# A change to a kernel

A Trainium2 kernel in raw Bass. Each change is traced through the code before it is run; then its result is given, and at the end why.

## The inputs

From the reference program:

~~~python
kernel_name = 'mk_adj_preln_d1_adj_r2_53883b'
_drawn_inputs = setup_inputs
def setup_inputs(seed: int=0):
    np.random.seed(seed)
    _w = jnp.asarray
    def _rec_inputs():
        import jax
        import jax.numpy as jnp
        _gk = jax.random.key(seed)
        x = 8.953e-05 + 1 * jax.random.normal(jax.random.fold_in(_gk, 1), (5000, 64), jnp.float32)
        _w = (1.0 + jnp.arange(5000, dtype=jnp.float32)) ** (-0.5)
        _w = _w / _w.mean()
        _pij = jnp.clip(0.0032 * _w[:, None] * _w[None, :], 0.0, 1.0)
        _a = jax.random.uniform(jax.random.fold_in(_gk, 2), (5000, 5000)) < _pij
        _a = jnp.logical_or(_a, jnp.eye(5000, dtype=bool))
        _af = _a.astype(jnp.float32)
        _af = _af * jax.random.uniform(jax.random.fold_in(_gk, 3), (5000, 5000), jnp.float32, 0.05, 1)
        adj = _af
        return (x, adj)
    x, adj = _rec_inputs()
    def _L0_gnn_setup():
        import jax, jax.numpy as jnp
        import numpy as np
        N = 5000
        F = 64
        H = 64
        EPS = 1e-07
        key = jax.random.key(seed)
        k1, k2, k3, k4, k5 = jax.random.split(key, 5)
        x = jax.random.normal(k1, (N, F), dtype=jnp.float32)
        adj_matrix = jax.random.uniform(k2, (N, N), dtype=jnp.float32)
        num_neighbors = jax.random.uniform(k3, (N,), dtype=jnp.float32)
        fc_w = jax.random.normal(k4, (H, 2 * F), dtype=jnp.float32) / np.sqrt(2 * F)
        fc_b = jax.random.normal(k5, (H,), dtype=jnp.float32) * 0.01
        return {'x': x, 'adj_matrix': adj_matrix, 'num_neighbors': num_neighbors, 'fc_w': fc_w, 'fc_b': fc_b}
    _L0_gnn_all = _L0_gnn_setup()
    _L0_gnn_in = {k: v for k, v in _L0_gnn_all.items() if k in ('num_neighbors', 'fc_w', 'fc_b')}
    del _L0_gnn_all
    return {'x': x, 'adj': adj, 'L0_gnn_num_neighbors': _L0_gnn_in['num_neighbors'], 'L0_gnn_fc_w': _L0_gnn_in['fc_w'], 'L0_gnn_fc_b': _L0_gnn_in['fc_b']}
def setup_inputs(seed=0):
    import zlib
    import numpy as np
    out = dict(_drawn_inputs(seed))
    spreads = {}
    factors = {}
    for name, (base, spread) in spreads.items():
        noise = np.random.default_rng([zlib.crc32(name.encode()), seed]).standard_normal(out[name].shape)
        drawn = base * np.exp(spread * noise) if base else spread * noise
        out[name] = jnp.asarray(drawn.astype(out[name].dtype))
    for name, factor in factors.items():
        out[name] = (out[name] * factor).astype(out[name].dtype)
    return out
~~~

## The kernel

This version passes the check below.

~~~python
from contextlib import ExitStack
import numpy as np
import concourse.bass as bass
from concourse import mybir
ALU = mybir.AluOpType
ACT = mybir.ActivationFunctionType
F32 = mybir.dt.float32
F32R = mybir.dt.float32r
AX_X = mybir.AxisListType.X
P = 128
BANK = 512
BANK_TILES = BANK // P
RAW = 6
SPLITS = RAW - 1
HALVES = 3
PEEL = 9
ROUND = 8
LN_EPS = 1e-5
DIV_EPS = 1e-7
def gnn_layer(nc, x, adj_t, num_neighbors, fc_t, fc_b, out):
    N, F = x.shape
    CH = N // P
    REM = N - CH * P
    TILES = CH + 1
    assert 0 < REM <= 32 and TILES % ROUND == 0 and (CH - PEEL) % RAW == 0 and 2 * F == P
    GROUPS = [(0, 16, 0), (16, 16, 4), (32, 8, 2)]
    G = len(GROUPS)
    assert sum(g[1] for g in GROUPS) == TILES
    WIDE = GROUPS[0][1] * P
    LOOPS = (CH - PEEL) // RAW
    def cols(g):
        t0, tiles, _ = GROUPS[g]
        return t0 * P, min(N, (t0 + tiles) * P) - t0 * P
    def banks(g):
        w = cols(g)[1]
        return [(GROUPS[g][2] + b, b * BANK, min(BANK, w - b * BANK)) for b in range(-(-w // BANK))]
    def split_index(q, s):
        return q * SPLITS + s
    def half_slot(s):
        return s % HALVES
    def half_slot_free(n, s):
        last = [s - d for d in range(1, RAW + 1) if (s - d) % RAW != SPLITS and half_slot((s - d) % RAW) == half_slot(s)][0]
        return n + (last - s) + 1
    with ExitStack() as ctx:
        def sb(name, shape, dt=F32):
            return ctx.enter_context(nc.sbuf_tensor(name, shape, dt))
        def sem(name):
            return ctx.enter_context(nc.semaphore(name))
        raw = [sb(f"raw{s}", [P, WIDE]) for s in range(RAW)]
        hi = [sb(f"hi{s}", [P, WIDE], F32R) for s in range(HALVES)]
        lo = [sb(f"lo{s}", [P, WIDE], F32R) for s in range(HALVES)]
        adj_rem = sb("adj_rem", [REM, WIDE])
        x_sb = sb("x_sb", [P, TILES, F])
        h_sb = sb("h_sb", [P, TILES, F])
        square = sb("square", [P, TILES, F])
        self_sb = sb("self_sb", [P, TILES, F])
        h_parts = sb("h_parts", [P, TILES, 2, F], F32R)
        w_split = [sb(f"w_split{s}", [P, 2 * F], F32R) for s in range(SPLITS)]
        w_plain = sb("w_plain", [P, 2 * F])
        w_rem = sb("w_rem", [REM, 2 * F])
        ht = [sb(f"ht{i}", [F + 1, ROUND * P]) for i in range(2)]
        sums = sb("sums", [P, WIDE])
        prod = sb("prod", [P, ROUND * F])
        w_self = sb("w_self", [F + 1, F])
        w_nbr = sb("w_nbr", [2 * F, F])
        nn = sb("nn", [P, TILES])
        rnn = sb("rnn", [P, TILES])
        ident = sb("ident", [P, P])
        mean = sb("mean", [P, TILES])
        var = sb("var", [P, TILES])
        std = sb("std", [P, TILES])
        rstd = sb("rstd", [P, TILES])
        psum = [ctx.enter_context(nc.psum_tensor(f"bank{b}", [P, BANK], F32)) for b in range(8)]
        T_BANKS, S_BANKS, Y_BANKS = (4, 5), (6, 7), (0, 1)
        x_cleared = sem("x_cleared")
        x_loaded = sem("x_loaded")
        nn_cleared = sem("nn_cleared")
        nn_loaded = sem("nn_loaded")
        weights_loaded = sem("weights_loaded")
        raw_loaded = [sem(f"raw_loaded{s}") for s in range(RAW)]
        rem_loaded = sem("rem_loaded")
        ln_dve = sem("ln_dve")
        ln_act = sem("ln_act")
        ident_cleared = sem("ident_cleared")
        ident_ready = sem("ident_ready")
        ones_ready = sem("ones_ready")
        h_hi_done = sem("h_hi_done")
        h_lo_done = sem("h_lo_done")
        plain_cleared = sem("plain_cleared")
        rem_ready = sem("rem_ready")
        staged = sem("staged")
        hi_done = sem("hi_done")
        lo_done = sem("lo_done")
        pe_done = sem("pe_done")
        rem_done = sem("rem_done")
        ht_transposed = sem("ht_transposed")
        ht_copied = sem("ht_copied")
        self_summed = sem("self_summed")
        self_copied = sem("self_copied")
        sums_copied = sem("sums_copied")
        y_ready = sem("y_ready")
        combine = sem("combine")
        out_ready = sem("out_ready")
        stored = sem("stored")
        rnn_chain = sem("rnn_chain")
        LN_STEPS = 7
        x_main = x[0:CH * P, :].rearrange("(p t) f -> p t f", t=CH)
        nn_main = num_neighbors[0:CH * P].rearrange("(p t) -> p t", t=CH)
        nn_rem = num_neighbors[CH * P:N].rearrange("(p t) -> p t", t=1)
        out_main = out[0:CH * P, :].rearrange("(p t) f -> p t f", t=CH)
        bias_row = fc_b.rearrange("(a f) -> a f", a=1)
        def bcast(v):
            return v.unsqueeze(2).to_broadcast([P, v.shape[1], F])
        def steps(eng, g, step, between=None):
            for c in range(PEEL):
                n = g * CH + c
                step(c, n, n // RAW, n % RAW)
                if between is not None:
                    between(c)
            with eng.Fori(0, LOOPS) as it:
                for j in range(RAW):
                    c0 = PEEL + j
                    n0 = g * CH + c0
                    step(it * RAW + c0, it * RAW + n0, it + n0 // RAW, n0 % RAW)
        def started(n, back):
            return not isinstance(n, int) or n >= back
        block = ctx.enter_context(nc.Block())
        @block.sync
        def _(sp):
            def load(g):
                c0, w = cols(g)
                def step(c, n, q, s):
                    if started(n, RAW):
                        if s < SPLITS:
                            sp.wait_ge(lo_done, split_index(q - 1, s) + 1)
                        else:
                            sp.wait_ge(pe_done, n - RAW + 1)
                    k0 = c * P
                    sp.dma_start(raw[s][:, 0:w], adj_t[bass.ds(k0, P), c0:c0 + w]).then_inc(raw_loaded[s], 16)
                return step
            def load_rem(g):
                c0, w = cols(g)
                if g:
                    sp.wait_ge(rem_done, g)
                sp.dma_start(adj_rem[:, 0:w], adj_t[CH * P:N, c0:c0 + w]).then_inc(rem_loaded, 16)
            def store(t0, t1):
                n_rows = min(t1, CH) - t0
                sp.dma_start(out_main[:, t0:t0 + n_rows, :], self_sb[:, t0:t0 + n_rows, :]).then_inc(stored, 16)
            sp.dma_start(x_sb[:, 0:CH, :], x_main).then_inc(x_loaded, 16)
            sp.wait_ge(x_cleared, 1)
            sp.dma_start(x_sb[0:REM, CH, :], x[CH * P:N, :]).then_inc(x_loaded, 16)
            for g in range(G):
                steps(sp, g, load(g), lambda c, g=g: load_rem(g) if c == PEEL - 1 else None)
                if g:
                    t0, tiles, _ = GROUPS[g - 1]
                    sp.wait_ge(out_ready, (t0 + tiles) // ROUND)
                    store(t0, t0 + tiles)
            t0, tiles, _ = GROUPS[G - 1]
            sp.wait_ge(out_ready, TILES // ROUND)
            store(t0, t0 + tiles)
            sp.dma_start(out[CH * P:N, :], self_sb[0:REM, CH, :]).then_inc(stored, 16)
            sp.wait_ge(stored, 16 * (G + 1))
        @block.gpsimd
        def _(pool):
            nc.gpsimd.memset(ident[:], 0.0).then_inc(ident_cleared, 1)
            pool.wait_ge(ident_cleared, 1)
            nc.gpsimd.affine_select(out=ident[:], in_=ident[:], compare_op=ALU.not_equal, fill=1.0, base=0,
                                    pattern=[[-1, P]], channel_multiplier=1).then_inc(ident_ready, 1)
            pool.wait_ge(plain_cleared, 2)
            pool.wait_ge(ln_dve, LN_STEPS)
            nc.gpsimd.tensor_copy(w_rem[:, 0:F], h_sb[0:REM, CH, :]).then_inc(rem_ready, 1)
            pool.wait_ge(h_hi_done, 1)
            pool.wait_ge(h_lo_done, 1)
            def step(c, n, q, s):
                if started(n, RAW):
                    pool.wait_ge(pe_done, n - RAW + 1)
                if s < SPLITS:
                    nc.gpsimd.tensor_copy(w_split[s][:].rearrange("p (a b f) -> p a b f", a=1, b=2),
                                          h_parts[:, bass.ds(c, 1), :, :]).then_inc(staged, 1)
                else:
                    nc.gpsimd.tensor_copy(w_plain[:, 0:F].rearrange("p (a f) -> p a f", a=1),
                                          h_sb[:, bass.ds(c, 1), :]).then_inc(staged, 1)
            for g in range(G):
                steps(pool, g, step)
        @block.scalar
        def _(act):
            act.wait_ge(nn_cleared, 1)
            act.dma_start(nn[:, 0:CH], nn_main).then_inc(nn_loaded, 16)
            act.dma_start(nn[0:REM, CH:TILES], nn_rem).then_inc(nn_loaded, 16)
            act.dma_start(w_self[0:F, :], fc_t[0:F, :]).then_inc(weights_loaded, 16)
            act.dma_start(w_self[F:F + 1, :], bias_row).then_inc(weights_loaded, 16)
            act.dma_start(w_nbr[0:F, :], fc_t[F:2 * F, :]).then_inc(weights_loaded, 16)
            act.dma_start(w_nbr[F:2 * F, :], fc_t[F:2 * F, :]).then_inc(weights_loaded, 16)
            def high(g):
                w = cols(g)[1]
                def step(c, n, q, s):
                    if s == SPLITS:
                        return
                    act.wait_ge(raw_loaded[s], 16 * q + 16)
                    free = half_slot_free(n, s)
                    if not isinstance(free, int) or free > 0:
                        act.wait_ge(pe_done, free)
                    nc.scalar.activation(hi[half_slot(s)][:, 0:w], raw[s][:, 0:w], ACT.Copy).then_inc(hi_done, 1)
                return step
            def ln_square():
                act.wait_ge(ln_dve, 2)
                nc.scalar.activation(square[:], h_sb[:], ACT.Square).then_inc(ln_act, 1)
            def ln_std():
                act.wait_ge(ln_dve, 4)
                nc.scalar.activation(std[:], var[:], ACT.Sqrt).then_inc(ln_act, 1)
            def split_h():
                act.wait_ge(ln_dve, LN_STEPS)
                nc.scalar.activation(h_parts[:, :, 0, :], h_sb[:], ACT.Copy).then_inc(h_hi_done, 1)
            def copy_ht(r):
                for i, b in enumerate(T_BANKS):
                    act.wait_ge(ht_transposed, 2 * r + i + 1)
                    if r >= 2 and i == 0:
                        act.wait_ge(self_summed, r - 1)
                    nc.scalar.activation(ht[r % 2][0:F, i * BANK:(i + 1) * BANK], psum[b][0:F, :],
                                         ACT.Copy).then_inc(ht_copied, 1)
            def copy_sums(g):
                act.wait_ge(rem_done, g + 1)
                if g:
                    act.wait_ge(y_ready, (GROUPS[g - 1][0] + GROUPS[g - 1][1]) // ROUND)
                for b, c0, w in banks(g):
                    nc.scalar.activation(sums[:, c0:c0 + w], psum[b][:, 0:w], ACT.Copy).then_inc(sums_copied, 1)
            for g in range(G):
                def between(c, g=g):
                    if g == 0 and c < HALVES:
                        (ln_square, ln_std, split_h)[c]()
                    if g == 0 and HALVES - 1 <= c < HALVES - 1 + TILES // ROUND:
                        copy_ht(c - HALVES + 1)
                    if g and c == 1:
                        copy_sums(g - 1)
                steps(act, g, high(g), between)
            copy_sums(G - 1)
        @block.vector
        def _(dve):
            nc.vector.memset(x_sb[:, CH, :], 0.0).then_inc(x_cleared, 1)
            nc.vector.memset(nn[:], 1.0).then_inc(nn_cleared, 1)
            for i in range(2):
                nc.vector.memset(ht[i][F:F + 1, :], 1.0).then_inc(ones_ready, 1)
            nc.vector.memset(w_plain[:], 0.0).then_inc(plain_cleared, 1)
            nc.vector.memset(w_rem[:], 0.0).then_inc(plain_cleared, 1)
            def low(g):
                w = cols(g)[1]
                def step(c, n, q, s):
                    if s == SPLITS:
                        return
                    dve.wait_ge(hi_done, split_index(q, s) + 1)
                    i = half_slot(s)
                    nc.vector.tensor_tensor(lo[i][:, 0:w], raw[s][:, 0:w], hi[i][:, 0:w].bitcast(F32),
                                            ALU.subtract).then_inc(lo_done, 1)
                return step
            def invert_neighbors():
                dve.wait_ge(nn_loaded, 32)
                nc.vector.tensor_scalar(nn[:], nn[:], DIV_EPS, None, ALU.add).then_inc(rnn_chain, 1)
                dve.wait_ge(rnn_chain, 2)
                nc.vector.reciprocal(rnn[:], nn[:]).then_inc(rnn_chain, 1)
            def center():
                dve.wait_ge(x_cleared, 1)
                dve.wait_ge(x_loaded, 32)
                nc.vector.tensor_reduce(mean[:], x_sb[:], AX_X, ALU.add).then_inc(rnn_chain, 1)
                dve.wait_ge(rnn_chain, 1)
                nc.vector.tensor_scalar(mean[:], mean[:], 1.0 / F, None, ALU.mult).then_inc(ln_dve, 1)
                dve.wait_ge(ln_dve, 1)
                nc.vector.tensor_tensor(h_sb[:], x_sb[:], bcast(mean[:]), ALU.subtract).then_inc(ln_dve, 1)
            def variance():
                dve.wait_ge(ln_act, 1)
                nc.vector.tensor_reduce(var[:], square[:], AX_X, ALU.add).then_inc(ln_dve, 1)
                dve.wait_ge(ln_dve, 3)
                nc.vector.tensor_scalar(var[:], var[:], 1.0 / F, LN_EPS, ALU.mult, ALU.add).then_inc(ln_dve, 1)
            def normalize():
                dve.wait_ge(ln_act, 2)
                nc.vector.reciprocal(rstd[:], std[:]).then_inc(ln_dve, 1)
                dve.wait_ge(ln_dve, 5)
                nc.vector.tensor_tensor(h_sb[:], h_sb[:], bcast(rstd[:]), ALU.mult).then_inc(ln_dve, 1)
                dve.wait_ge(ln_dve, 6)
                nc.vector.tensor_scalar(h_sb[:], h_sb[:], 0.0, None, ALU.max).then_inc(ln_dve, 1)
            def low_h():
                dve.wait_ge(h_hi_done, 1)
                nc.vector.tensor_tensor(h_parts[:, :, 1, :], h_sb[:], h_parts[:, :, 0, :].bitcast(F32),
                                        ALU.subtract).then_inc(h_lo_done, 1)
            def copy_self(r):
                dve.wait_ge(self_summed, r + 1)
                nc.vector.tensor_copy(self_sb[:, r * ROUND:(r + 1) * ROUND, :],
                                      psum[S_BANKS[r % 2]][:].rearrange("p (t f) -> p t f", f=F)).then_inc(self_copied, 1)
            def finish(r):
                t = slice(r * ROUND, (r + 1) * ROUND)
                p3 = prod[:].rearrange("p (t f) -> p t f", f=F)
                dve.wait_ge(y_ready, r + 1)
                if r == 0:
                    dve.wait_ge(rnn_chain, 3)
                nc.vector.tensor_tensor(p3, psum[Y_BANKS[r % 2]][:].rearrange("p (t f) -> p t f", f=F),
                                        bcast(rnn[:, t]), ALU.mult).then_inc(combine, 1)
                dve.wait_ge(combine, 2 * r + 1)
                dve.wait_ge(self_copied, TILES // ROUND)
                nc.vector.tensor_tensor(self_sb[:, t, :], p3, self_sb[:, t, :], ALU.add).then_inc(combine, 1)
                dve.wait_ge(combine, 2 * r + 2)
                nc.vector.scalar_tensor_tensor(self_sb[:, t, :], self_sb[:, t, :], 0.0, x_sb[:, t, :],
                                               ALU.max, ALU.add).then_inc(out_ready, 1)
            center()
            for g in range(G):
                def between(c, g=g):
                    if g == 0 and c == 0:
                        variance()
                    if g == 0 and c == 1:
                        normalize()
                    if g == 0 and c == 2:
                        low_h()
                    if g == 0 and 3 <= c < 3 + TILES // ROUND:
                        copy_self(c - 3)
                    if g == 0 and c == PEEL - 1:
                        invert_neighbors()
                    if g and c in (4, 6):
                        finish(GROUPS[g - 1][0] // ROUND + (c - 4) // 2)
                steps(dve, g, low(g), between)
            finish(GROUPS[G - 1][0] // ROUND)
        @block.tensor
        def _(pe):
            def transpose_h(r):
                for i in range(ROUND):
                    t = r * ROUND + i
                    b = T_BANKS[i // BANK_TILES]
                    if r and i == 0:
                        pe.wait_ge(ht_copied, 2 * r)
                    last = nc.tensor.transpose(psum[b][0:F, (i % BANK_TILES) * P:(i % BANK_TILES + 1) * P],
                                               h_sb[:, t, :], ident[:])
                    if i % BANK_TILES == BANK_TILES - 1:
                        last.then_inc(ht_transposed, 1)
            def self_part(r):
                pe.wait_ge(ht_copied, 2 * (r + 1))
                if r >= 2:
                    pe.wait_ge(self_copied, r - 1)
                for i in range(ROUND):
                    last = nc.tensor.matmul(psum[S_BANKS[r % 2]][:, i * F:(i + 1) * F],
                                            ht[r % 2][:, i * P:(i + 1) * P], w_self[:], start=True, stop=True)
                last.then_inc(self_summed, 1)
            def neighbor_part(r, g):
                i0 = r * ROUND - GROUPS[g][0]
                before = sum(len(banks(k)) for k in range(g))
                pe.wait_ge(sums_copied, before + min(len(banks(g)), -(-(i0 + ROUND) // BANK_TILES)))
                if r >= 2:
                    pe.wait_ge(combine, 2 * (r - 2) + 1)
                for i in range(ROUND):
                    last = nc.tensor.matmul(psum[Y_BANKS[r % 2]][:, i * F:(i + 1) * F],
                                            sums[:, (i0 + i) * P:(i0 + i + 1) * P], w_nbr[:], start=True, stop=True)
                last.then_inc(y_ready, 1)
            def remainder(g):
                pe.wait_ge(rem_loaded, 16 * (g + 1))
                for b, c0, w in banks(g):
                    last = nc.tensor.matmul(psum[b][:, 0:w], w_rem[:], adj_rem[:, c0:c0 + w], start=False, stop=True)
                last.then_inc(rem_done, 1)
            def multiply(g):
                def step(c, n, q, s):
                    first = isinstance(c, int) and c == 0
                    pe.wait_ge(staged, n + 1)
                    if s < SPLITS:
                        i = half_slot(s)
                        pe.wait_ge(hi_done, split_index(q, s) + 1)
                        for b, c0, w in banks(g):
                            nc.tensor.matmul(psum[b][:, 0:w], w_split[s][:], hi[i][:, c0:c0 + w],
                                             start=first, stop=False)
                        pe.wait_ge(lo_done, split_index(q, s) + 1)
                        for b, c0, w in banks(g):
                            last = nc.tensor.matmul(psum[b][:, 0:w], w_split[s][:], lo[i][:, c0:c0 + w],
                                                    start=False, stop=False)
                    else:
                        pe.wait_ge(raw_loaded[s], 16 * q + 16)
                        for b, c0, w in banks(g):
                            last = nc.tensor.matmul(psum[b][:, 0:w], w_plain[:], raw[s][:, c0:c0 + w],
                                                    start=first, stop=False)
                    last.then_inc(pe_done, 1)
                return step
            pe.wait_ge(ident_ready, 1)
            pe.wait_ge(ln_dve, LN_STEPS)
            transpose_h(0)
            pe.wait_ge(ones_ready, 2)
            pe.wait_ge(weights_loaded, 64)
            pe.wait_ge(rem_ready, 1)
            for g in range(G):
                if g == 1:
                    pe.wait_ge(self_copied, TILES // ROUND)
                if g == 2:
                    pe.wait_ge(sums_copied, len(banks(0)))
                def between(c, g=g):
                    if g == 0 and c < TILES // ROUND:
                        self_part(c)
                        if c + 1 < TILES // ROUND:
                            transpose_h(c + 1)
                    if g and c in (2, 4):
                        neighbor_part(GROUPS[g - 1][0] // ROUND + (c - 2) // 2, g - 1)
                steps(pe, g, multiply(g), between)
                remainder(g)
            neighbor_part(GROUPS[G - 1][0] // ROUND, G - 1)
def kernel(x, adj, L0_gnn_num_neighbors, L0_gnn_fc_w, L0_gnn_fc_b):
    import concourse.bacc as _bacc
    from concourse.bass_utils import run_bass_kernel_spmd as _run
    x = np.ascontiguousarray(x)
    n, f = x.shape
    whole = n // P * P
    order = np.concatenate([np.arange(whole).reshape(P, whole // P).T.ravel(), np.arange(whole, n)])
    arrays = {
        "x": x,
        "adj_t": np.ascontiguousarray(np.asarray(adj)[order][:, order].T),
        "num_neighbors": np.ascontiguousarray(L0_gnn_num_neighbors),
        "fc_t": np.ascontiguousarray(np.asarray(L0_gnn_fc_w).T),
        "fc_b": np.ascontiguousarray(L0_gnn_fc_b),
    }
    nc = _bacc.Bacc("TRN2", target_bir_lowering=False, num_devices=1)
    args = [nc.dram_tensor(k, v.shape, mybir.dt.from_np(v.dtype), kind="ExternalInput").ap() for k, v in arrays.items()]
    out = nc.dram_tensor("out", (n, f), F32, kind="ExternalOutput").ap()
    gnn_layer(nc, *args, out)
    r = _run(nc, [arrays], core_ids=[0])
    return r.results[0]["out"]
~~~

## The check

Each version is built for the chip and then run in the instruction-level simulator with its race detector on. The run must end, and the outputs must be finite and agree with the reference within bounds. A version can fail by a data race, a semaphore race, a deadlock, NaN or inf, wrong values, a read of memory that it has not written, or a refusal by the build. The simulator fills memory that was never written with NaN and refuses most reads of bytes that still belong to an earlier tile. The race detector takes semaphore waits and drains, with what follows from them, as order. Queue order serves between TensorE's matmuls and transposes, except in the row-tile case below; on another engine it does not order a compute instruction's write after an earlier compute instruction's read, whatever the distance. It also counts as data races, when nothing orders them, two engines on one PSUM bank and 32-partition quadrant, reads included; two matmuls from different row tiles of one tiling mode into one bank and quadrant; and two Pool instructions in which different Q7 cores both read or both write the same 16 partitions, the cores being counted from each operand's start partition. A wait on an engine's compute instruction covers its earlier compute instructions. Most reads of SBUF or PSUM bytes last written under another tensor's name are refused, padding included.

## Change 1, to the kernel above

~~~diff
--- before.py
+++ after.py
@@ -28,6 +28,8 @@
     assert sum(g[1] for g in GROUPS) == TILES
     WIDE = GROUPS[0][1] * P
     LOOPS = (CH - PEEL) // RAW
+    SELF_AT = 2
+    FINISH_AT = (5, 8)
     def cols(g):
         t0, tiles, _ = GROUPS[g]
         return t0 * P, min(N, (t0 + tiles) * P) - t0 * P
@@ -71,9 +73,9 @@
         std = sb("std", [P, TILES])
         rstd = sb("rstd", [P, TILES])
         psum = [ctx.enter_context(nc.psum_tensor(f"bank{b}", [P, BANK], F32)) for b in range(8)]
-        T_BANKS, S_BANKS, Y_BANKS = (4, 5), (6, 7), (0, 1)
+        T_BANKS, S_BANK, Y_BANK = (2, 3), 0, [1, 1, 0, 1, 0]
         x_cleared = sem("x_cleared")
-        x_loaded = sem("x_loaded")
+        x_loaded = [sem("x_loaded_first"), sem("x_loaded_rest")]
         nn_cleared = sem("nn_cleared")
         nn_loaded = sem("nn_loaded")
         weights_loaded = sem("weights_loaded")
@@ -103,7 +105,9 @@
         out_ready = sem("out_ready")
         stored = sem("stored")
         rnn_chain = sem("rnn_chain")
-        LN_STEPS = 7
+        table_loaded = sem("table_loaded")
+        LN_OPS = 8
+        PARTS = [(0, ROUND), (ROUND, TILES)]
         x_main = x[0:CH * P, :].rearrange("(p t) f -> p t f", t=CH)
         nn_main = num_neighbors[0:CH * P].rearrange("(p t) -> p t", t=CH)
         nn_rem = num_neighbors[CH * P:N].rearrange("(p t) -> p t", t=1)
@@ -146,9 +150,10 @@
             def store(t0, t1):
                 n_rows = min(t1, CH) - t0
                 sp.dma_start(out_main[:, t0:t0 + n_rows, :], self_sb[:, t0:t0 + n_rows, :]).then_inc(stored, 16)
-            sp.dma_start(x_sb[:, 0:CH, :], x_main).then_inc(x_loaded, 16)
+            sp.dma_start(x_sb[:, 0:ROUND, :], x_main[:, 0:ROUND, :]).then_inc(x_loaded[0], 16)
+            sp.dma_start(x_sb[:, ROUND:CH, :], x_main[:, ROUND:CH, :]).then_inc(x_loaded[1], 16)
             sp.wait_ge(x_cleared, 1)
-            sp.dma_start(x_sb[0:REM, CH, :], x[CH * P:N, :]).then_inc(x_loaded, 16)
+            sp.dma_start(x_sb[0:REM, CH, :], x[CH * P:N, :]).then_inc(x_loaded[1], 16)
             for g in range(G):
                 steps(sp, g, load(g), lambda c, g=g: load_rem(g) if c == PEEL - 1 else None)
                 if g:
@@ -167,8 +172,6 @@
             nc.gpsimd.affine_select(out=ident[:], in_=ident[:], compare_op=ALU.not_equal, fill=1.0, base=0,
                                     pattern=[[-1, P]], channel_multiplier=1).then_inc(ident_ready, 1)
             pool.wait_ge(plain_cleared, 2)
-            pool.wait_ge(ln_dve, LN_STEPS)
-            nc.gpsimd.tensor_copy(w_rem[:, 0:F], h_sb[0:REM, CH, :]).then_inc(rem_ready, 1)
             pool.wait_ge(h_hi_done, 1)
             pool.wait_ge(h_lo_done, 1)
             def step(c, n, q, s):
@@ -180,11 +183,18 @@
                 else:
                     nc.gpsimd.tensor_copy(w_plain[:, 0:F].rearrange("p (a f) -> p a f", a=1),
                                           h_sb[:, bass.ds(c, 1), :]).then_inc(staged, 1)
+            def rest_of_h(c):
+                if c == ROUND - 1:
+                    pool.wait_ge(h_hi_done, 2)
+                    pool.wait_ge(h_lo_done, 2)
+                    nc.gpsimd.tensor_copy(w_rem[:, 0:F], h_sb[0:REM, CH, :]).then_inc(rem_ready, 1)
             for g in range(G):
-                steps(pool, g, step)
+                steps(pool, g, step, rest_of_h if g == 0 else None)
         @block.scalar
         def _(act):
             act.wait_ge(nn_cleared, 1)
+            nc.scalar.activation(std[:, 0:1], nn[:, 0:1], ACT.Sqrt).then_inc(table_loaded, 1)
+            act.wait_ge(table_loaded, 1)
             act.dma_start(nn[:, 0:CH], nn_main).then_inc(nn_loaded, 16)
             act.dma_start(nn[0:REM, CH:TILES], nn_rem).then_inc(nn_loaded, 16)
             act.dma_start(w_self[0:F, :], fc_t[0:F, :]).then_inc(weights_loaded, 16)
@@ -202,15 +212,18 @@
                         act.wait_ge(pe_done, free)
                     nc.scalar.activation(hi[half_slot(s)][:, 0:w], raw[s][:, 0:w], ACT.Copy).then_inc(hi_done, 1)
                 return step
-            def ln_square():
-                act.wait_ge(ln_dve, 2)
-                nc.scalar.activation(square[:], h_sb[:], ACT.Square).then_inc(ln_act, 1)
-            def ln_std():
-                act.wait_ge(ln_dve, 4)
-                nc.scalar.activation(std[:], var[:], ACT.Sqrt).then_inc(ln_act, 1)
-            def split_h():
-                act.wait_ge(ln_dve, LN_STEPS)
-                nc.scalar.activation(h_parts[:, :, 0, :], h_sb[:], ACT.Copy).then_inc(h_hi_done, 1)
+            def ln_square(part):
+                t0, t1 = PARTS[part]
+                act.wait_ge(ln_dve, LN_OPS * part + 3)
+                nc.scalar.activation(square[:, t0:t1, :], h_sb[:, t0:t1, :], ACT.Square).then_inc(ln_act, 1)
+            def ln_std(part):
+                t0, t1 = PARTS[part]
+                act.wait_ge(ln_dve, LN_OPS * part + 5)
+                nc.scalar.activation(std[:, t0:t1], var[:, t0:t1], ACT.Sqrt).then_inc(ln_act, 1)
+            def split_h(part):
+                t0, t1 = PARTS[part]
+                act.wait_ge(ln_dve, LN_OPS * (part + 1))
+                nc.scalar.activation(h_parts[:, t0:t1, 0, :], h_sb[:, t0:t1, :], ACT.Copy).then_inc(h_hi_done, 1)
             def copy_ht(r):
                 for i, b in enumerate(T_BANKS):
                     act.wait_ge(ht_transposed, 2 * r + i + 1)
@@ -224,12 +237,15 @@
                     act.wait_ge(y_ready, (GROUPS[g - 1][0] + GROUPS[g - 1][1]) // ROUND)
                 for b, c0, w in banks(g):
                     nc.scalar.activation(sums[:, c0:c0 + w], psum[b][:, 0:w], ACT.Copy).then_inc(sums_copied, 1)
+            ln_square(0)
+            ln_std(0)
+            split_h(0)
             for g in range(G):
                 def between(c, g=g):
-                    if g == 0 and c < HALVES:
-                        (ln_square, ln_std, split_h)[c]()
-                    if g == 0 and HALVES - 1 <= c < HALVES - 1 + TILES // ROUND:
-                        copy_ht(c - HALVES + 1)
+                    if g == 0 and 1 <= c <= 3:
+                        (ln_square, ln_std, split_h)[c - 1](1)
+                    if g == 1 and SELF_AT <= c < SELF_AT + TILES // ROUND:
+                        copy_ht(c - SELF_AT)
                     if g and c == 1:
                         copy_sums(g - 1)
                 steps(act, g, high(g), between)
@@ -257,93 +273,104 @@
                 nc.vector.tensor_scalar(nn[:], nn[:], DIV_EPS, None, ALU.add).then_inc(rnn_chain, 1)
                 dve.wait_ge(rnn_chain, 2)
                 nc.vector.reciprocal(rnn[:], nn[:]).then_inc(rnn_chain, 1)
-            def center():
-                dve.wait_ge(x_cleared, 1)
-                dve.wait_ge(x_loaded, 32)
-                nc.vector.tensor_reduce(mean[:], x_sb[:], AX_X, ALU.add).then_inc(rnn_chain, 1)
-                dve.wait_ge(rnn_chain, 1)
-                nc.vector.tensor_scalar(mean[:], mean[:], 1.0 / F, None, ALU.mult).then_inc(ln_dve, 1)
-                dve.wait_ge(ln_dve, 1)
-                nc.vector.tensor_tensor(h_sb[:], x_sb[:], bcast(mean[:]), ALU.subtract).then_inc(ln_dve, 1)
-            def variance():
-                dve.wait_ge(ln_act, 1)
-                nc.vector.tensor_reduce(var[:], square[:], AX_X, ALU.add).then_inc(ln_dve, 1)
-                dve.wait_ge(ln_dve, 3)
-                nc.vector.tensor_scalar(var[:], var[:], 1.0 / F, LN_EPS, ALU.mult, ALU.add).then_inc(ln_dve, 1)
-            def normalize():
-                dve.wait_ge(ln_act, 2)
-                nc.vector.reciprocal(rstd[:], std[:]).then_inc(ln_dve, 1)
-                dve.wait_ge(ln_dve, 5)
-                nc.vector.tensor_tensor(h_sb[:], h_sb[:], bcast(rstd[:]), ALU.mult).then_inc(ln_dve, 1)
-                dve.wait_ge(ln_dve, 6)
-                nc.vector.tensor_scalar(h_sb[:], h_sb[:], 0.0, None, ALU.max).then_inc(ln_dve, 1)
-            def low_h():
-                dve.wait_ge(h_hi_done, 1)
-                nc.vector.tensor_tensor(h_parts[:, :, 1, :], h_sb[:], h_parts[:, :, 0, :].bitcast(F32),
-                                        ALU.subtract).then_inc(h_lo_done, 1)
+            def center(part):
+                t0, t1 = PARTS[part]
+                if part:
+                    dve.wait_ge(x_loaded[1], 32)
+                else:
+                    dve.wait_ge(x_loaded[0], 16)
+                nc.vector.tensor_reduce(mean[:, t0:t1], x_sb[:, t0:t1, :], AX_X, ALU.add).then_inc(ln_dve, 1)
+                dve.wait_ge(ln_dve, LN_OPS * part + 1)
+                nc.vector.tensor_scalar(mean[:, t0:t1], mean[:, t0:t1], 1.0 / F, None, ALU.mult).then_inc(ln_dve, 1)
+                dve.wait_ge(ln_dve, LN_OPS * part + 2)
+                nc.vector.tensor_tensor(h_sb[:, t0:t1, :], x_sb[:, t0:t1, :], bcast(mean[:, t0:t1]),
+                                        ALU.subtract).then_inc(ln_dve, 1)
+            def variance(part):
+                t0, t1 = PARTS[part]
+                dve.wait_ge(ln_act, 2 * part + 1)
+                nc.vector.tensor_reduce(var[:, t0:t1], square[:, t0:t1, :], AX_X, ALU.add).then_inc(ln_dve, 1)
+                dve.wait_ge(ln_dve, LN_OPS * part + 4)
+                nc.vector.tensor_scalar(var[:, t0:t1], var[:, t0:t1], 1.0 / F, LN_EPS, ALU.mult,
+                                        ALU.add).then_inc(ln_dve, 1)
+            def normalize(part):
+                t0, t1 = PARTS[part]
+                dve.wait_ge(ln_act, 2 * part + 2)
+                nc.vector.reciprocal(rstd[:, t0:t1], std[:, t0:t1]).then_inc(ln_dve, 1)
+                dve.wait_ge(ln_dve, LN_OPS * part + 6)
+                nc.vector.tensor_tensor(h_sb[:, t0:t1, :], h_sb[:, t0:t1, :], bcast(rstd[:, t0:t1]),
+                                        ALU.mult).then_inc(ln_dve, 1)
+                dve.wait_ge(ln_dve, LN_OPS * part + 7)
+                nc.vector.tensor_scalar(h_sb[:, t0:t1, :], h_sb[:, t0:t1, :], 0.0, None, ALU.max).then_inc(ln_dve, 1)
+            def low_h(part):
+                t0, t1 = PARTS[part]
+                dve.wait_ge(h_hi_done, part + 1)
+                nc.vector.tensor_tensor(h_parts[:, t0:t1, 1, :], h_sb[:, t0:t1, :],
+                                        h_parts[:, t0:t1, 0, :].bitcast(F32), ALU.subtract).then_inc(h_lo_done, 1)
             def copy_self(r):
                 dve.wait_ge(self_summed, r + 1)
                 nc.vector.tensor_copy(self_sb[:, r * ROUND:(r + 1) * ROUND, :],
-                                      psum[S_BANKS[r % 2]][:].rearrange("p (t f) -> p t f", f=F)).then_inc(self_copied, 1)
+                                      psum[S_BANK][:].rearrange("p (t f) -> p t f", f=F)).then_inc(self_copied, 1)
             def finish(r):
                 t = slice(r * ROUND, (r + 1) * ROUND)
                 p3 = prod[:].rearrange("p (t f) -> p t f", f=F)
                 dve.wait_ge(y_ready, r + 1)
                 if r == 0:
                     dve.wait_ge(rnn_chain, 3)
-                nc.vector.tensor_tensor(p3, psum[Y_BANKS[r % 2]][:].rearrange("p (t f) -> p t f", f=F),
+                nc.vector.tensor_tensor(p3, psum[Y_BANK[r]][:].rearrange("p (t f) -> p t f", f=F),
                                         bcast(rnn[:, t]), ALU.mult).then_inc(combine, 1)
                 dve.wait_ge(combine, 2 * r + 1)
-                dve.wait_ge(self_copied, TILES // ROUND)
+                dve.wait_ge(self_copied, r + 1)
                 nc.vector.tensor_tensor(self_sb[:, t, :], p3, self_sb[:, t, :], ALU.add).then_inc(combine, 1)
                 dve.wait_ge(combine, 2 * r + 2)
                 nc.vector.scalar_tensor_tensor(self_sb[:, t, :], self_sb[:, t, :], 0.0, x_sb[:, t, :],
                                                ALU.max, ALU.add).then_inc(out_ready, 1)
-            center()
+            center(0)
+            variance(0)
+            normalize(0)
+            low_h(0)
             for g in range(G):
                 def between(c, g=g):
-                    if g == 0 and c == 0:
-                        variance()
-                    if g == 0 and c == 1:
-                        normalize()
-                    if g == 0 and c == 2:
-                        low_h()
-                    if g == 0 and 3 <= c < 3 + TILES // ROUND:
-                        copy_self(c - 3)
+                    if g == 0 and c <= 3:
+                        (center, variance, normalize, low_h)[c](1)
                     if g == 0 and c == PEEL - 1:
                         invert_neighbors()
-                    if g and c in (4, 6):
-                        finish(GROUPS[g - 1][0] // ROUND + (c - 4) // 2)
+                    if g == 1 and SELF_AT < c <= SELF_AT + TILES // ROUND:
+                        copy_self(c - SELF_AT - 1)
+                    if g and c in FINISH_AT:
+                        finish(GROUPS[g - 1][0] // ROUND + FINISH_AT.index(c))
                 steps(dve, g, low(g), between)
             finish(GROUPS[G - 1][0] // ROUND)
         @block.tensor
         def _(pe):
             def transpose_h(r):
+                if r:
+                    pe.wait_ge(ht_copied, 2 * r)
+                else:
+                    pe.wait_ge(sums_copied, len(banks(0)))
                 for i in range(ROUND):
                     t = r * ROUND + i
                     b = T_BANKS[i // BANK_TILES]
-                    if r and i == 0:
-                        pe.wait_ge(ht_copied, 2 * r)
                     last = nc.tensor.transpose(psum[b][0:F, (i % BANK_TILES) * P:(i % BANK_TILES + 1) * P],
                                                h_sb[:, t, :], ident[:])
                     if i % BANK_TILES == BANK_TILES - 1:
                         last.then_inc(ht_transposed, 1)
             def self_part(r):
                 pe.wait_ge(ht_copied, 2 * (r + 1))
-                if r >= 2:
-                    pe.wait_ge(self_copied, r - 1)
+                if r:
+                    pe.wait_ge(self_copied, r)
                 for i in range(ROUND):
-                    last = nc.tensor.matmul(psum[S_BANKS[r % 2]][:, i * F:(i + 1) * F],
+                    last = nc.tensor.matmul(psum[S_BANK][:, i * F:(i + 1) * F],
                                             ht[r % 2][:, i * P:(i + 1) * P], w_self[:], start=True, stop=True)
                 last.then_inc(self_summed, 1)
             def neighbor_part(r, g):
                 i0 = r * ROUND - GROUPS[g][0]
                 before = sum(len(banks(k)) for k in range(g))
                 pe.wait_ge(sums_copied, before + min(len(banks(g)), -(-(i0 + ROUND) // BANK_TILES)))
-                if r >= 2:
-                    pe.wait_ge(combine, 2 * (r - 2) + 1)
+                users = [k for k in range(r) if Y_BANK[k] == Y_BANK[r]]
+                if users:
+                    pe.wait_ge(combine, 2 * users[-1] + 1)
                 for i in range(ROUND):
-                    last = nc.tensor.matmul(psum[Y_BANKS[r % 2]][:, i * F:(i + 1) * F],
+                    last = nc.tensor.matmul(psum[Y_BANK[r]][:, i * F:(i + 1) * F],
                                             sums[:, (i0 + i) * P:(i0 + i + 1) * P], w_nbr[:], start=True, stop=True)
                 last.then_inc(y_ready, 1)
             def remainder(g):
@@ -372,25 +399,22 @@
                                                     start=first, stop=False)
                     last.then_inc(pe_done, 1)
                 return step
-            pe.wait_ge(ident_ready, 1)
-            pe.wait_ge(ln_dve, LN_STEPS)
-            transpose_h(0)
-            pe.wait_ge(ones_ready, 2)
-            pe.wait_ge(weights_loaded, 64)
-            pe.wait_ge(rem_ready, 1)
             for g in range(G):
-                if g == 1:
-                    pe.wait_ge(self_copied, TILES // ROUND)
                 if g == 2:
-                    pe.wait_ge(sums_copied, len(banks(0)))
+                    pe.wait_ge(ht_copied, 2 * (TILES // ROUND))
                 def between(c, g=g):
-                    if g == 0 and c < TILES // ROUND:
-                        self_part(c)
-                        if c + 1 < TILES // ROUND:
-                            transpose_h(c + 1)
-                    if g and c in (2, 4):
-                        neighbor_part(GROUPS[g - 1][0] // ROUND + (c - 2) // 2, g - 1)
+                    if g == 1 and SELF_AT < c <= SELF_AT + TILES // ROUND:
+                        self_part(c - SELF_AT - 1)
+                    if g == 1 and SELF_AT <= c < SELF_AT + TILES // ROUND:
+                        transpose_h(c - SELF_AT)
+                    if g and c + 1 in FINISH_AT:
+                        neighbor_part(GROUPS[g - 1][0] // ROUND + FINISH_AT.index(c + 1), g - 1)
                 steps(pe, g, multiply(g), between)
+                if g == 0:
+                    pe.wait_ge(rem_ready, 1)
+                    pe.wait_ge(ident_ready, 1)
+                    pe.wait_ge(ones_ready, 2)
+                    pe.wait_ge(weights_loaded, 64)
                 remainder(g)
             neighbor_part(GROUPS[G - 1][0] // ROUND, G - 1)
 def kernel(x, adj, L0_gnn_num_neighbors, L0_gnn_fc_w, L0_gnn_fc_b):
~~~

### Trace

1. The diff in order.
 - `SELF_AT = 2` and `FINISH_AT = (5, 8)` are added as schedule positions.
 - Banks: T `(4,5)` becomes `(2,3)`, S `(6,7)` becomes 0, Y becomes `[1,1,0,1,0]`.
 - `x_loaded` becomes two semaphores; `table_loaded`, `LN_OPS = 8` and `PARTS` are new.
 - Sync: the load of x is split at tile 8.
 - Pool: the `w_rem` copy moves to c = 7 of group 0.
 - Scalar: a dummy Sqrt into `std[:, 0:1]`; the layer norm is done in two parts; `copy_ht` moves to group 1.
 - Vector: `center`, `variance`, `normalize` and `low_h` take a part; `copy_self` and `finish` are moved.
 - Tensor: the transposes and self parts move to group 1, the start wait on `ln_dve` is dropped, and the other start waits move to just before `remainder(0)`.

2. Constants: CH = 39, REM = 8, TILES = 40, LOOPS = 5. PARTS are tiles 0..7 and 8..39. Group 0 accumulates in banks 0–3, group 1 in 4–7, group 2 in 2–3. There are five rounds of eight tiles.

3. x load. `x_loaded[0]` gets 16 from one DMA and `center(0)` waits for 16. `x_loaded[1]` gets 16 + 16 and `center(1)` waits for 32, the full count of both. Does the memset of tile 39 precede the reduce? The remainder DMA is issued after `sp.wait_ge(x_cleared, 1)`, so the 32 covers it. Closed.

4. Dummy Sqrt. It reads `nn[:, 0:1]` after `nn_cleared`, and the value is 1.0, so it is finite. It writes `std[:, 0:1]`, and `act.wait_ge(table_loaded, 1)` orders it before both the DMA into `nn` and the later `ln_std(0)` write. Closed.

5. `ln_dve` counts for part 0: reduce 1, scale 2, subtract 3; `ln_square` waits for 3. The variance reduce makes 4, its scale 5; `ln_std` waits for 5. Reciprocal 6, multiply 7, max 8; `split_h` waits for 8. Part 1 gives 9..16, with waits 9, 10, 11, 12, 13, 14, 15 and 16. The `ln_act` waits are 1, 2 and then 3, 4. All of these agree with the increments.

6. What did the old reduce increment? The old `center` had `tensor_reduce(mean[:], ...).then_inc(rnn_chain, 1)`. The new one has `.then_inc(ln_dve, 1)`, which is why LN_OPS is 8 where LN_STEPS was 7. So the other users of `rnn_chain` need a recount.

7. `invert_neighbors` is unchanged:
 `tensor_scalar(nn[:], nn[:], DIV_EPS, None, ALU.add).then_inc(rnn_chain, 1)`
 `dve.wait_ge(rnn_chain, 2)`
 `reciprocal(rnn[:], nn[:]).then_inc(rnn_chain, 1)`.
 Before the change: the reduce made 1, the add 2, the wait for 2 passed, the reciprocal made 3, and `finish(0)` waits for 3. After the change: the semaphore starts at 0 and the add makes 1. Does anything else raise it? The remaining `rnn_chain` increments in the whole kernel are the add and the reciprocal. The reciprocal stands behind the wait on the same engine. The value stays at 1 and the wait for 2 can never be met.

8. Is the wait reached? `between` calls `invert_neighbors()` when g = 0 and c == PEEL − 1 = 8, a Python peel position, so it is always emitted. `dve.wait_ge(nn_loaded, 32)` is met by the two scalar-queue DMAs. What the Vector engine needs before that point: c = 0..3 run `(center, variance, normalize, low_h)[c](1)`.
 - Scalar runs `ln_square(1)` after its c = 1, waiting for `ln_dve` 11 from `center(1)` after Vector's c = 0.
 - `variance(1)` needs `ln_act` 3; `ln_std(1)` after c = 2 needs 13; `normalize(1)` needs `ln_act` 4; `split_h(1)` after c = 3 needs 16; `low_h(1)` needs `h_hi_done` 2.
 Each is produced at the same or an earlier position, so none of these blocks.

9. The rest of the path to c = 8. Pool starts after `h_hi_done` 1 and `h_lo_done` 1, which come before the group loop. It stages tiles 0..7, all in part 0, and at c = 7 waits for the second counts, which Scalar's and Vector's c = 3 supply. Tensor's steps in group 0 wait only on `staged`, `hi_done`, `lo_done` and `raw_loaded`. Scalar's step for n = 3 waits for `pe_done` ≥ 3 − 3 + 1 = 1, which is available. So Vector's steps n = 0..8 complete and the stuck wait is reached.

10. What stops after it. Vector issues no step for n = 9 (s = 3, q = 1), so `lo_done` stays at the count of n = 0..8, which is 8. Tensor at n = 9 waits for `lo_done` ≥ 1·5 + 3 + 1 = 9. `pe_done` halts at 9, then Pool, Scalar and Sync stall in turn. No output store is issued, because the first needs `out_ready`.

11. Could a race come earlier? Pool reads `h_sb` tile 5 and `h_parts` tiles 0..4, 6 and 7 while Vector and Scalar write tiles 8..39: different bytes. `w_rem` is copied after both second counts and before `rem_ready`. Banks 0–3 hold only Tensor writes during group 0, since T, S and Y use starts in group 1. Nothing is found before the stuck wait.

12. Remaining places, for completeness.
 - `transpose_h(0)` waits for `sums_copied` 4, so banks 0–3 are drained. Its later rounds wait for `ht_copied` 2r.
 - Bank 0: `self_part(r)` waits for `self_copied` r. `neighbor_part(2)` reuses bank 0 with no Y user before it; Tensor's group 2 steps wait on `lo_done` values that Vector raises after `copy_self(4)`, so that read is covered.
 - Bank 1: round 1 waits for `combine` 1 and round 3 for 3. Round 4 in bank 0 waits for 5.
 - Group 2 reuses banks 2–3 after `ht_copied` 10.
 These close, but execution does not get to them.

13. Weighing. One fault was found, and it holds on every schedule: the first increment of `rnn_chain` was moved to `ln_dve`, while `dve.wait_ge(rnn_chain, 2)` kept its old count, with only the add's increment before it and the reciprocal's behind it. The Trainium skill's page on debugging hangs names an unsatisfiable semaphore wait as a usual cause of a hang at kernel level. The forecast is a hang of the Vector engine at the end of group 0's peel, with the other engines stalling behind it.

Verdict before the run: it deadlocks (chance of passing: 2 in 100).

### Result

The version deadlocked.

~~~text
DeadlockException: Deadlock detected!
simulate(): machine quiescent with 15 timeline(s) still parked — deadlock:
  Core 0: DVE waits for an instruction of its own.
  The program has branches, so an instruction said to be still to come may never run.
  Core 0: DVE is stuck at I-1026 (Reciprocal, kernel.py:275): rnn_chain (Sem136) is 1 and must be >= 2. DVE I-1026 (Reciprocal, kernel.py:275) would add 1, but DVE is stuck at it.
  Core 0: ACT is stuck at I-781 (Activation, kernel.py:213): pe_done (Sem125) is 9 and must be >= 10. PE I-1325 (Matmult, kernel.py:393) would add 1, but comes 3 instructions after I-1322, where PE is stuck; 35 more instructions would add to it.
  Core 0: PL is stuck at I-1935 (FusedRegOps, just before kernel.py:181): pe_done (Sem125) is 9 and must be >= 10. PE I-1325 (Matmult, kernel.py:393) would add 1, but comes 
~~~

## Trying a fix

Steps 6 and 7 found it: the message has the Reciprocal of kernel.py:275 at rnn_chain 1, needing 2. A repair must lower that wait to 1 and the wait in finish from 3 to 2. Restoring the reduce's increment would upset LN_OPS.

~~~diff
--- before.py
+++ after.py
@@ -272,5 +272,5 @@
                 dve.wait_ge(nn_loaded, 32)
                 nc.vector.tensor_scalar(nn[:], nn[:], DIV_EPS, None, ALU.add).then_inc(rnn_chain, 1)
-                dve.wait_ge(rnn_chain, 2)
+                dve.wait_ge(rnn_chain, 1)
                 nc.vector.reciprocal(rnn[:], nn[:]).then_inc(rnn_chain, 1)
             def center(part):
@@ -316,5 +316,5 @@
                 dve.wait_ge(y_ready, r + 1)
                 if r == 0:
-                    dve.wait_ge(rnn_chain, 3)
+                    dve.wait_ge(rnn_chain, 2)
                 nc.vector.tensor_tensor(p3, psum[Y_BANK[r]][:].rearrange("p (t f) -> p t f", f=F),
                                         bcast(rnn[:, t]), ALU.mult).then_inc(combine, 1)
~~~

The add alone brings rnn_chain to 1 and the reciprocal to 2, so both waits are met and each still covers the write it guards. The risk is a second fault in group 1 or 2, which never ran. Recounting self_copied, combine, ht_copied and sums_copied there finds each bank drained before reuse and every wait fed from the same or an earlier position, so a pass is likely. Chance of passing: 90 in 100.

The patched version passed the check.

The pass confirms the two counts together; neither hunk was run alone, and the patched version was not run on a chip. It cures the fault, adds no order beyond what the read of `nn` and the read of `rnn` need, and gives up no part of the change. "A repair must lower that wait" is too strong: putting the reduce's increment back on `rnn_chain` would also serve, if all the counts were redone. `center` now runs twice, so the two reduces alone would bring `rnn_chain` to 2, and the old wait for 2 would no longer cover the add. The wait before the reciprocal would have to be for 3 and the one in `finish` for 4, the scale in `center` would need a wait on `rnn_chain` again, and `LN_OPS` and the `ln_dve` waits would need a recount.

## Why change 1 failed

The rule is that a wait is met only by increments that can happen before it, so the counts on a semaphore follow the increments that remain on it. It comes from the code's own counts. Before the change, the reduce in `center()` supplied the first count, which made 2 and 3 the right values. A chip would hang too: the Trainium skill's page on debugging hangs lists unsatisfiable semaphore waits among the usual causes.

The trace in hindsight. Step 7 decided it, prepared by step 6, which saw the increment move and called for a recount of `rnn_chain`; both hold. The `pe_done` count in step 10 agrees with the message, while the `lo_done` counts, 8 against 9, follow from the code alone. The patched version's run settles for the simulator the places that step 12 closed without a run: the reuse of banks 0 to 3 and the `combine` waits. Step 7 lists the wait of `finish(0)` for 3 but does not say that it too needed a new count.

To carry over. When a change moves an increment from one semaphore to another, recount every wait on both semaphores. On the old one, check that each count can be reached from the increments that are left without any that can come only after the wait, such as one behind it on the same engine, and that it still includes the increment of the write that it guards.
